# A change to a kernel

A Trainium2 kernel in raw Bass. Each change is traced through the code before it is run; then its result is given, and at the end why.

## The inputs

From the reference program:

~~~python
kernel_name = 'mk_xattn_ffn_d4_seqx_r8_a59b2f'
~~~

The reference program's inputs, by name, type and shape:

~~~text
x: float32 [32, 128, 128]
ctx_1024: float32 [32, 128, 128]
L0_xattn_Wg: float32 [128, 8]
L0_xattn_bg: float32 [8]
L0_xattn_W1: float32 [8, 128, 512]
L0_xattn_b1: float32 [8, 512]
L0_xattn_W2: float32 [8, 512, 128]
L0_xattn_b2: float32 [8, 128]
L0_ffn_centroids: float32 [8, 128]
L0_ffn_routing_bias: float32 [8]
L0_ffn_Wfc_r: float32 [8, 512, 128]
L0_ffn_Wproj_r: float32 [8, 128, 512]
L0_ffn_Wfc_sh: float32 [2, 512, 128]
L0_ffn_Wproj_sh: float32 [2, 128, 512]
L1_xattn_Wq: float32 [128, 128]
L1_xattn_bq: float32 [128]
L1_xattn_Wk: float32 [128, 128]
L1_xattn_bk: float32 [128]
L1_xattn_Wv: float32 [128, 128]
L1_xattn_bv: float32 [128]
L1_xattn_Wo: float32 [128, 128]
L1_xattn_bo: float32 [128]
L1_ffn_gate_w: float32 [8, 128]
L1_ffn_fc1_w: float32 [8, 512, 128]
L1_ffn_fc1_b: float32 [8, 1, 512]
L1_ffn_fc2_w: float32 [8, 512, 128]
L1_ffn_fc2_b: float32 [8, 1, 128]
L2_xattn_w_concat: float32 [128, 128]
L2_ffn_weight: float32 [128, 128]
L2_ffn_bias: float32 [128]
L3_xattn_Wq: float32 [16, 128, 8]
L3_xattn_Wk: float32 [16, 128, 8]
L3_xattn_Wv: float32 [16, 128, 8]
L3_xattn_Wo: float32 [128, 128]
L3_ffn_router_w: float32 [32, 128]
L3_ffn_router_bias: float32 [32]
L3_ffn_gate_w: float32 [32, 128, 128]
L3_ffn_up_w: float32 [32, 128, 128]
L3_ffn_down_w: float32 [32, 128, 128]
L3_ffn_sgate_w: float32 [512, 128]
L3_ffn_sup_w: float32 [512, 128]
L3_ffn_sdown_w: float32 [128, 512]
~~~

## The kernel

This version passes the check below. Parts that the changes do not touch are left out, as marked.

~~~python
from contextlib import ExitStack
import numpy as np
import concourse.bass as bass
from concourse import mybir
F32 = mybir.dt.float32
F32R = mybir.dt.float32r
BF16 = mybir.dt.bfloat16
F16 = mybir.dt.float16
FP8 = mybir.dt.float8e4
U32 = mybir.dt.uint32
I32 = mybir.dt.int32
ALU = mybir.AluOpType
ACT = mybir.ActivationFunctionType
AX = mybir.AxisListType
D = 128
TILES = 32
N = TILES * D
CH = 512
CHUNKS = N // CH
# ... lines 20 to 72 left out
def setup_phase(k, x, ctxT, router_w, router_b, logits, turned_bias):
    nc = k.nc
    with ExitStack() as here:
# ... lines 76 to 94 left out
        def _(sp):
# ... lines 96 to 110 left out
            sp.dma_start(k.X[:, :N // 2], x[:, :N // 2]).then_inc(k.x_loaded.sem, 16)
            sp.dma_start(k.X[:, N // 2:], x[:, N // 2:]).then_inc(k.x_loaded.sem, 16)
# ... lines 113 to 116 left out
        def _(pool):
            for s in (unit,):
                pool.nop().then_inc(s.sem, s.credit)
            made(pool, pool.memset(k.ident[:], 0.0))
            pool.affine_select(out=k.ident[:], in_=k.ident[:], compare_op=ALU.not_equal, fill=1.0,
# ... lines 122 to 151 left out
        def _(pe):
# ... lines 153 to 156 left out
            for n in range(2):
                last = pe.transpose(psb[:8, D * n:D * n + D], by_column[:, n], k.ident[:])
# ... lines 159 to 188 left out
def norm_phase(k, name, add_y=False, routed=0, add_xn=False, router=None, quant=None, rows=False, columns=True, send=0, top=0, arrives=None, pairs=PAIRS, groups=1, both=False, warm=None):
    nc = k.nc
    chunks_here = 2 * pairs
    tiles_here = chunks_here * TPC
    turns = bool(columns or router or quant)
    pairs_of = [range(g * pairs // groups, (g + 1) * pairs // groups) for g in range(groups)]
    with ExitStack() as here:
# ... lines 196 to 206 left out
        psa = [k.ps(f"{name}_psa{u}", here) for u in range(2)]
# ... lines 208 to 221 left out
        normed = k.counter("normed", pairs if both else chunks_here, slots=4)
        normed_too = k.counter("rawtaken", pairs * both)
# ... lines 224 to 286 left out
        def _(act):
# ... lines 288 to 290 left out
            if add_y:
                with act.Fori(0, pairs) as it:
                    for u in range(2):
                        c = it * 2 + u
                        act.wait_ge(returned.sem, returned.free(c))
                        act.sem_inc(k.passed, 1)
                        act.activation(ystage[:, u], k.Y[:, cols(c)], ACT.Copy).then_inc(staged.sem, 1)
            for c in range(chunks_here * bool(routed)):
                weigh_rows(k, act, got[:, c % FETCHED], brought[c % FETCHED], weighed, c, routed)
            def normalise(w):
                c = 2 * w + 1
                if not rows:
                    act.wait_ge(turned.sem, turned.free(c))
                for i in range(c * TPC, c * TPC + TPC):
                    last = act.activation(normal(2 * (w % 2) + 1, i % TPC, c), k.X[:, cols(i, D)], ACT.Identity,
                                          scale=rstd[:, i:i + 1], bias=shift[:, i:i + 1])
                last.then_inc(normed_too.sem, 1)
            for g, mine in enumerate(pairs_of):
                these = slice(2 * TPC * mine[0], 2 * TPC * (mine[-1] + 1))
                act.wait_ge(var_eps.sem, var_eps.done(g))
                act.activation(std[:, these], var[:, these], ACT.Sqrt).then_inc(rooted.sem, 1)
                if both:
                    act.wait_ge(inverted.sem, inverted.done(g))
                    act.wait_ge(shifts.sem, shifts.done(g))
                    for w in mine if not turns else mine[:1]:
                        normalise(w)
            if not turns:
                return
            for it in range(pairs):
                if both and it + 1 < pairs:
                    normalise(it + 1)
                for u in range(2):
                    c = it * 2 + u
                    act.wait_ge(turned.sem, turned.done(c))
                    if columns or quant:
                        act.wait_ge(low.sem, low.free(c))
                    if router:
                        act.wait_ge(scored.sem, scored.free(c))
                    act.activation(xs[:, u], psb[u][:], ACT.Copy).then_inc(taken.sem, 1)
                    if columns and not quant:
                        act.sem_inc(k.passed, 1)
                        act.activation(k.xn[:, 0, cols(c)], psb[u][:], ACT.Copy).then_inc(high.sem, 1)
                if quant:
                    for u in range(2):
                        c = it * 2 + u
                        act.wait_ge(scored.sem, scored.done(c))
                        act.wait_ge(kept.sem, kept.free(c))
                        act.activation(o16[:, u], psl[u][:], ACT.Copy).then_inc(rounded.sem, 1)
                    for u in range(2):
                        c = it * 2 + u
                        act.wait_ge(rounded.sem, rounded.done(c))
                        act.activation(k.Y[:, cols(c)], o16[:, u], ACT.Identity, bias=bq[:]).then_inc(kept.sem, 1)
        @block.tensor
        def _(pe):
            for s in (returned, turned, scored):
                pe.nop().then_inc(s.sem, s.credit)
            if turns:
                if add_y:
                    with pe.Fori(0, pairs) as it:
                        for u in range(2):
                            c = it * 2 + u
                            pe.wait_ge(staged.sem, staged.done(c))
                            pe.wait_ge(added.sem, added.free(c))
                            for t in range(TPC):
                                last = pe.transpose(psa[u][:, D * t:D * t + D], ystage[:, u, D * t:D * t + D], k.ident[:])
                            last.then_inc(returned.sem, 1)
                if warm:
                    behind, count = warm
                    if behind is not None:
                        pe.wait_ge(kept_mv.sem, kept_mv.done(behind))
                    for _ in range(count):
                        pe.matmul(psl[0][:], k.ident[:], k.xn[:, 0, :CH].bitcast(F32), start=True, stop=True)
                if n_loads:
                    pe.wait_ge(loaded.sem, loaded.done(n_loads - 1))
                if quant:
                    pe.wait_ge(wquant.sem, wquant.done(0))
                for i2 in range(pairs // 2):
                    for w in range(2):
                        for u in range(2):
                            c = i2 * 4 + (2 * w + u)
                            free = high if columns and not quant else taken
                            wait_normed(pe, c)
                            pe.wait_ge(free.sem, free.free(c))
# ... lines 374 to 379 stand in the diff
                                pe.wait_ge(taken.sem, taken.done(c))
                                pe.wait_ge(kept.sem, kept.free(c))
                                for t in range(TPC):
                                    last = pe.matmul(psl[u][:, E * t:E * t + E], xs[:, u, D * t:D * t + D], wr[:],
                                                     start=True, stop=True, skip_group_check=True)
                                last.then_inc(scored.sem, 1)
                            if quant:
                                pe.wait_ge(low.sem, low.done(c))
                                pe.wait_ge(rounded.sem, rounded.free(c))
                                pe.matmul(psl[u][:], wq[:], x16[:, u], start=True, stop=True).then_inc(scored.sem, 1)
        if add_xn:
            @block.gpsimd
            def _(pool):
                pool.nop().then_inc(xn_added.sem, xn_added.credit)
                for c in range(chunks_here):
                    wait_normed(pool, c)
                    here_x = k.X[:, cols(c)].rearrange("p (t d) -> p t d", d=D)
                    pool.tensor_tensor(here_x, here_x, k.rows[:, c * TPC:c * TPC + TPC, :D], ALU.add) \
                        .then_inc(xn_added.sem, 1)
                pool.wait_ge(xn_added.sem, xn_added.done(chunks_here - 1))
        if send:
            @block.gpsimd
            def _(pool):
                pool.wait_ge(k.blank.sem, k.blank.done(BLANKS_FIRST - 1))
                for c in range(-(-send // TPC)):
                    wait_normed(pool, c)
                    send_rows(k, pool, k.rows, top, k.early_rows.sem, range(c * TPC, min(send, c * TPC + TPC)))
        @block.vector
        def _(dve):
            for s in (added, stats, merged, kept_mv, var_eps, inverted, shifts, normed, low, wquant) + \
                    ((high,) if quant else (kept,)):
                dve.nop().then_inc(s.sem, s.credit)
            if n_loads:
                dve.wait_ge(loaded.sem, loaded.done(n_loads - 1))
            if arrives is not None:
                dve.wait_ge(arrives.sem, arrives.done(1))
            if quant:
                link(dve, dve.tensor_scalar(wf[:], wf[:], 448.0, -448.0, ALU.min, ALU.max))
                link(dve, dve.tensor_scalar(step[:].bitcast(U32), wf[:].bitcast(U32), 0x7F800000, None,
                                            ALU.bitwise_and))
                link(dve, dve.tensor_scalar(step[:], step[:], 2.0 ** -6, 1.5 * 2.0 ** 20, ALU.max, ALU.mult))
                link(dve, dve.tensor_tensor(wf[:], wf[:], step[:], ALU.add))
                dve.tensor_tensor(wq[:], wf[:], step[:], ALU.subtract).then_inc(wquant.sem, 1)
            def statistics(it):
                chunks = [(u, it * 2 + u) for u in range(2)]
                if add_y:
                    for u, c in chunks:
                        dve.wait_ge(returned.sem, returned.done(c))
                        dve.tensor_tensor(k.X[:, cols(c)], k.X[:, cols(c)], psa[u][:], ALU.add).then_inc(added.sem, 1)
                if routed:
                    add_rows(k, dve, got, weighed, added, chunks, routed)
                for u, c in chunks:
                    if add_y:
                        dve.wait_ge(added.sem, added.done(c))
                    if routed:
                        dve.wait_ge(added.sem, added.done(all_added(c)))
                    dve.wait_ge(merged.sem, merged.free(c))
                    for t in range(TPC):
                        last = dve.bn_stats(bst[:, u, t], k.X[:, bass.ds(c * CH + D * t, D)])
                    last.then_inc(stats.sem, 1)
                for u, c in chunks:
                    dve.wait_ge(stats.sem, stats.done(c))
                    dve.wait_ge(kept_mv.sem, kept_mv.free(c))
                    for t in range(TPC):
                        last = dve.bn_aggr(agg[:, u, t], bst[:, u, t])
                    last.then_inc(merged.sem, 1)
                for u, c in chunks:
                    dve.wait_ge(merged.sem, merged.done(c))
                    dve.tensor_copy(mv[:, cols(c, TPC * 2)], agg[:, u].rearrange("p t s -> p (t s)")) \
                        .then_inc(kept_mv.sem, 1)
            def roots(g):
                mine = pairs_of[g]
                these = slice(2 * TPC * mine[0], 2 * TPC * (mine[-1] + 1))
                both_of = mv[:].rearrange("p (t s) -> p t s", s=2)
                dve.wait_ge(kept_mv.sem, kept_mv.done(2 * mine[-1] + 1))
                dve.tensor_scalar(var[:, these], both_of[:, these, 1], EPS, None, ALU.add).then_inc(var_eps.sem, 1)
                dve.wait_ge(rooted.sem, rooted.done(g))
                dve.reciprocal(rstd[:, these], std[:, these]).then_inc(inverted.sem, 1)
                dve.wait_ge(inverted.sem, inverted.done(g))
                if both:
# ... lines 460 to 471 left out
            def split(w):
                chunks = [(u, 2 * w + u) for u in range(2)]
                for u, c in chunks:
# ... lines 475 to 481 left out
                    elif columns:
                        dve.wait_ge(high.sem, high.done(c))
                        dve.tensor_tensor(k.xn[:, 1, cols(c)], xs[:, u], k.xn[:, 0, cols(c)].bitcast(F32),
# ... lines 485 to 506 left out
            for w in range(pairs):
                if w + 1 < pairs:
# ... lines 509 to 517 left out
OUT_ROWS = TOP * N + 95 * 256
# ... lines 519 to 521 left out
def blank_source(k, part):
    return k.xn[:].rearrange("p s n -> p (s n)")[:, :BLANKS[part] * DW].bitcast(F32)
# ... lines 524 to 528 left out
def route_phase(k, name, E, top, logits, rule, blocks, size=CH, bias=None, cap=None, send=0, blank=False):
# ... lines 530 to 532 left out
    PARTS = N // size
    sort = E > 8
    tpb = size // D
    with ExitStack() as here:
# ... lines 537 to 545 left out
        before = k.sb(f"{name}_before", [128, 128], BF16, here)
# ... lines 547 to 603 left out
        def _(pool):
# ... lines 605 to 617 left out
            const(pool, pool.iota(k.ids[:, :blocks * tpb], [[D, blocks * tpb]], base=top * N, channel_multiplier=1))
# ... lines 619 to 661 left out
        def _(dve):
# ... lines 663 to 780 left out
            link(dve, dve.tensor_scalar(diag[:, 0], k.ident[:], tab[:, 0:1], None, ALU.mult))
            dve.tensor_scalar(diag[:, 1], k.ident[:], tab[:, 1:2], None, ALU.mult).then_inc(tabled.sem, 1)
# ... lines 783 to 789 left out
def moe_phase(k, name, kind, E, top, blocks, w_dram, bias=None, shared=0, fixed=0, sent_before=0, blank=False):
# ... lines 791 to 804 left out
    with ExitStack() as here:
# ... lines 806 to 907 left out
        def _(pe):
            def shared_up(t):
                n, c = t % shared, t // shared
                xh, xl = (k.xn[:, part, c * CH:c * CH + CH] for part in range(2))
# ... lines 912 to 931 left out
            def turn_back(o):
                pe.wait_ge(evac.sem, evac.done(o))
                pe.wait_ge(zout.sem, zout.free(o))
                for i in range(TPC):
                    last = pe.transpose(psz[:, D * i:D * i + D], ys[:, o % 2, D * i:D * i + D], k.ident[:])
# ... lines 937 to 948 left out
            def turn(b):
# ... lines 950 to 952 left out
                for i in range(TPB):
                    last = pe.transpose(pst[:, D * i:D * i + D], xr[:, b % ROWS_IN, i, :D], k.ident[:])
# ... lines 955 to 1088 left out
def gated_phase(k, name, E, top, w_dram, shared, router, logits, out):
# ... lines 1090 to 1102 left out
    with ExitStack() as here:
# ... lines 1104 to 1134 left out
        before = k.sb(f"{name}_before", [128, 128], BF16, here)
# ... lines 1136 to 1150 left out
        psa = [k.ps(f"{name}_psa{u}", here, (128, 2 * CH)) for u in range(2)]
        psb = [k.ps(f"{name}_psb{u}", here, (128, 2 * CH)) for u in range(2)]
        ps_in, ps_all, ps_tab = psa[0][:, :W], psa[1][:, :W], psb[0][:, :D]
        psu, psy, psz = psa, [b[:, :CH] for b in psb], psb[0][:, CH:]
        pst, psr = [b[:, :D] for b in psb], [b[:, CH:CH + D] for b in psb]
        psg, psh = [a[:, :UP] for a in psa], [a[:, CH:CH + D] for a in psa]
        psn, psl = [a[:, CH:] for a in psa], [psb[1][:, u * CH:u * CH + TPC * E] for u in range(2)]
# ... lines 1158 to 1281 left out
        def _(pe):
# ... lines 1283 to 1285 left out
            def turn_normal(m):
# ... lines 1287 to 1290 left out
                for t in range(TPC):
                    done = pe.transpose(psn[u][:, D * t:D * t + D], k.rows[:, c * TPC + t, :D], k.ident[:])
# ... lines 1293 to 1315 left out
            def up(t):
                n, c = t % shared, t // shared
                xh, xl = (k.xn[:, part, c * CH:c * CH + CH] for part in range(2))
# ... lines 1319 to 1332 left out
            def turn_back(o):
                pe.wait_ge(evac.sem, evac.done(o))
                pe.wait_ge(zout.sem, zout.free(o))
                for i in range(TPC):
                    done = pe.transpose(psz[:, D * i:D * i + D], ys[:, o % 2, D * i:D * i + D], k.ident[:])
# ... lines 1338 to 1355 left out
            def one(n, stage):
                if stage == "turn":
# ... lines 1358 to 1361 left out
                    pe.transpose(pst[n % 2], xr[:, n // 2 % XIN, n % 2], k.ident[:]).then_inc(turned.sem, 1)
# ... lines 1363 to 1369 left out
                elif stage == "back":
# ... lines 1371 to 1373 left out
                    pe.transpose(psh[n % 2], hrow[:, n % 3], k.ident[:]).then_inc(hturned.sem, 1)
# ... lines 1375 to 1393 left out
        def _(act):
# ... lines 1395 to 1406 left out
            for m, c in enumerate(late):
# ... lines 1408 to 1412 left out
                act.activation(k.xn[:, 0, cols(c)], psn[m % 2], ACT.Copy).then_inc(xhigh.sem, 1)
# ... lines 1414 to 1453 left out
        def _(dve):
# ... lines 1455 to 1457 left out
            def route(h):
# ... lines 1459 to 1501 left out
                dve.tensor_scalar(diag[:], k.ident[:], tab[:], None, ALU.mult).then_inc(tabled.sem, 1)
# ... lines 1503 to 1521 left out
            def split_x(m):
                c = late[m]
                dve.wait_ge(xhigh.sem, xhigh.done(m))
                dve.tensor_tensor(k.xn[:, 1, cols(c)], xs[:, m % 2], k.xn[:, 0, cols(c)].bitcast(F32), ALU.subtract) \
# ... lines 1526 to 1615 left out
def attention_phase(k, name, kind, w_q=None, w_k=None, w_v=None, w_o=None, b_q=None, b_k=None, b_v=None, b_o=None,
# ... lines 1617 to 1624 left out
    with ExitStack() as here:
# ... lines 1626 to 1718 left out
        def _(sp):
# ... lines 1720 to 1729 left out
            with sp.Fori(0, CHUNKS // 2) as i:
                for u in range(2):
# ... lines 1732 to 1741 left out
                    else:
# ... lines 1743 to 1746 left out
                        sp.dma_start(stat_rows[:, cols(c, 2 * CH)].rearrange("p (s q) -> p s q", s=2),
                                     k.xn[:, :, cols(c)].bitcast(F32)).then_inc(stat_out.sem, 16)
# ... lines 1749 to 1834 left out
        def _(pe):
# ... lines 1836 to 1840 left out
            def chunk_piece(i, u, q):
# ... lines 1842 to 1846 left out
                if q == 3:
                    pe.wait_ge(piece_out.sem, piece_out.done(i * 8 + (4 * u + 2)))
                    for t in range(TPC):
                        last = pe.transpose(psm[:, D * t:D * t + D], vtmp[:, D * t:D * t + D], k.ident[:])
# ... lines 1851 to 1854 left out
                if q < 2 and order[q] == 0:
                    xh, xl = (k.xn[:, part, cols(c)] for part in range(2))
# ... lines 1857 to 1859 left out
            def scores(i, j, g):
                u, b, half = (j // BPC) % 2, j % BPC, (j // 2) % 2
                if g == 0 and j == 0 and isinstance(i, int) and i == 0:
                    for _ in range(8):
                        pe.matmul(pss[GROUPS - 1][:], k.ident[:], k.xn[:, 0, :CH].bitcast(F32), start=True, stop=True)
# ... lines 1865 to 1874 left out
            def tpose(i, j, g):
# ... lines 1876 to 1878 left out
                for h in range(4):
                    last = pe.transpose(pst[g % 2][:, D * h:D * h + D], expd[:, g, D * h:D * h + D], k.ident[:])
# ... lines 1881 to 1897 left out
            def turn_raw(i, j):
                pe.wait_ge(rawtaken.sem, rawtaken.done(batch(i, j)))
                pe.wait_ge(xadded.sem, xadded.free(batch(i, j)))
                for o in range(2):
                    last = pe.transpose(psr[:, 2 * D + D * o:3 * D + D * o], oraw[:, j % 2, D * o:D * o + D], k.ident[:])
                last.then_inc(rawturned.sem, 1)
            def turn(i, j):
                pe.wait_ge(onorm.sem, onorm.done(batch(i, j)))
                pe.transpose(psr[:, :D], ost[:, j % 2], k.ident[:]).then_inc(oturned.sem, 1)
# ... lines 1907 to 2101 left out
def softmax_phase(k, name, w_q=None, w_k=None, w_v=None, w_o=None, ctx_tok=None):
# ... lines 2103 to 2110 left out
    with ExitStack() as here:
# ... lines 2112 to 2201 left out
        def _(sp):
# ... lines 2203 to 2208 left out
            def store_queries(c):
                sp.dma_start(stat_rows[:, cols(c, 2 * CH)].rearrange("p (s q) -> p s q", s=2),
                             k.xn[:, :, cols(c)].bitcast(F32)).then_inc(stat_out.sem, 16)
# ... lines 2212 to 2258 left out
        def _(pool):
# ... lines 2260 to 2275 left out
            def split(i, u, q):
# ... lines 2277 to 2282 left out
                else:
                    high, low = (k.xn[:, part, cols(c)] for part in range(2))
# ... lines 2285 to 2310 left out
        def _(pe):
            for s in (pieces, max_turned, fit, octets, values, rawturned, oturned, oproj):
                pe.nop().then_inc(s.sem, s.credit)
            def idle_products(count):
                for _ in range(count):
                    pe.matmul(psx[0][:], k.ident[:], k.X[:, :CH], start=True, stop=True)
# ... lines 2317 to 2321 left out
            def chunk_piece(i, u, q):
                c, n = chunk(i, u), piece(i, u, q)
                pe.wait_ge(piece_out.sem, piece_out.free(n))
                if q == TURN:
                    for t in range(TPC):
                        last = pe.transpose(psm[:, D * t:D * t + D], tmp[:, 1, D * t:D * t + D], k.ident[:])
# ... lines 2328 to 2331 left out
                if q == QUERIES:
                    xh, xl = (k.xn[:, part, cols(c)] for part in range(2))
# ... lines 2334 to 2344 left out
            def turn_max(i, j):
# ... lines 2346 to 2348 left out
                pe.matmul(psm[ROWS:, :D], mxs[:, j % 2].bitcast(F32), k.ident[:], start=True, stop=True) \
# ... lines 2350 to 2375 left out
            def turn_raw(i, j):
                pe.wait_ge(rawtaken.sem, rawtaken.done(batch(i, j)))
                pe.wait_ge(xadded.sem, xadded.free(batch(i, j)))
                for o in range(2):
                    last = pe.transpose(psr[:, 2 * D + D * o:3 * D + D * o], oraw[:, j % 2, D * o:D * o + D], k.ident[:])
                last.then_inc(rawturned.sem, 1)
            def turn(i, j):
                pe.wait_ge(onorm.sem, onorm.done(batch(i, j)))
                pe.transpose(psr[:, :D], ost[:, j % 2], k.ident[:]).then_inc(oturned.sem, 1)
# ... lines 2385 to 2560 left out
def network(nc, a, out):
    with ExitStack() as ctx, ExitStack() as early:
        k = Core(nc, ctx)
        k.X = k.sb("X", [128, N])
        k.rows = k.sb("Y", [128, TILES, DW])
        k.Y = k.rows[:].rearrange("p t w -> p (t w)")[:, :N]
        k.xn = k.sb("xn", [128, 2, N], F32R)
        k.scratch = k.sb("scratch", [128, N // 2])
        k.ident = k.sb("ident", [D, D])
# ... lines 2570 to 2579 left out
        k.mov_rows, k.stat_rows = (nc.dram_tensor(f"{s}_rows", (128, 2 * N), F32, kind="Internal").ap()
# ... lines 2581 to 2595 left out
        norm_phase(k, "n1", routed=2, add_xn=True, router=(a["L0f_cT"], None, 8, logits(8)), rows=True, warm=(3, 8))
# ... lines 2597 to 2600 left out
        norm_phase(k, "n3", router=(a["L1f_gT"], None, 8, logits(8)), rows=True, columns=False, both=True, warm=(1, 7))
        route_phase(k, "r3", 8, 2, logits(8), "softmax", blocks=32, size=256, cap=2 * N // 8, send=2)
# ... lines 2603 to 2608 left out
        norm_phase(k, "n7", router=(a["L3f_rT"], a["L3f_rb"], 32, logits(32)), rows=True, pairs=PAIRS // 2, warm=(None, 4))
        early.close()
        gated_phase(k, "m7", 32, 4, a["L3f_w"], 4, (a["L3f_rT"], a["L3f_rb"]), logits(32), out)
def _lay_out(v):
    v = {n: np.asarray(a) for n, a in v.items()}
    def tokens(x):
        return x.reshape(TILES, D, D).transpose(1, 0, 2).reshape(D, N)
# ... lines 2616 to 2635 left out
    laid = {
        "x": tokens(v["x"]), "ctxT": v["ctx_1024"].reshape(N, D).T, "ctx_tok": tokens(v["ctx_1024"]),
# ... lines 2638 to 2653 left out
def kernel(**inputs):
# ... lines 2655 to 2660 left out
    out = nc.dram_tensor("out_x", (D, N), F32, kind="ExternalOutput").ap()
# ... lines 2662 to 2665 left out
~~~

## The check

Each version is built for the chip and then run in the instruction-level simulator with its race detector on. The run must end, and the outputs must be finite and agree with the reference within bounds. A version can fail by a data race, a semaphore race, a deadlock, NaN or inf, wrong values, a read of memory that it has not written, or a refusal by the build. The simulator fills memory that was never written with NaN and refuses most reads of bytes that still belong to an earlier tile.

## Change 1, to the kernel above

~~~diff
--- before.py
+++ after.py
@@ -374,6 +374,9 @@
                             for t in range(TPC):
                                 last = pe.transpose(psb[u][:, D * t:D * t + D], normal(2 * w + u, t, c), k.ident[:])
                             last.then_inc(turned.sem, 1)
+                        if warm:
+                            for _ in range(2):
+                                pe.matmul(psa[0][:, :2 * D], k.ident[:], k.xn[:, 1, N - 2 * D:].bitcast(F32), start=True, stop=True)
                         for u in range(2):
                             c = i2 * 4 + (2 * w + u)
                             if router:
~~~

### Trace

1. The diff has one hunk, in `norm_phase`, in the `@block.tensor` function. After the transposes of chunks `u = 0, 1` and before the router products, `if warm:` adds two matmuls per pair. Stationary operand: `k.ident[:]`. Moving operand: `k.xn[:, 1, N - 2 * D:].bitcast(F32)`. Output: `psa[0][:, :2 * D]`. No semaphore, wait or allocation is added.

2. Which calls take it? Three printed ones do: `n1` with `warm=(3, 8)`, `n3` with `warm=(1, 7)`, and `n7` with `warm=(None, 4)`. With `range(pairs // 2)` times `range(2)` trips, `n1` adds 4 groups (8 chunks of `CH = 512`), and `n7` adds 2 (`pairs=PAIRS // 2`).

3. Are the operands legal? N = 32·128 = 4096, so the read covers columns 3840 to 4095 of part 1, 256 elements. `k.ident` is [128, 128] F32 and the bitcast makes the moving side F32 as well. The output is 256 fp32 = 1024 bytes, within one 2 KiB bank. The Trainium skill puts the limit at 512 fp32 output columns, and TensorE writes PSUM. Operands close as legal.

4. Does `psa[0]` collide with another engine? Its printed accessors are the transposes under `if add_y:` and DVE's `tensor_tensor(..., psa[u][:], ALU.add)`, also under `if add_y:`. None of `n1`, `n3`, `n7` passes `add_y`, so both are off. Both new products use `start=True` and nothing printed reads their result. PE to PE writes land in program order. No collision shows in the printed lines.

5. Who writes the bytes read? In `norm_phase`, part 1 is written by DVE in `split(w)`: `dve.tensor_tensor(k.xn[:, 1, cols(c)], xs[:, u], k.xn[:, 0, cols(c)].bitcast(F32), ...)`, under `elif columns:`. `n3` has `columns=False`, so that write is off. `n7` has chunks 0 to 3, columns 0 to 2047, disjoint from 3840 on. `n1` has `columns` at its default True and `quant=None`, so it writes chunks 0 to 7. Chunk 7 is columns 3584 to 4095, which contains the whole new read. Whether part 1 was filled before `n1` lies in an omitted call, so no unwritten-memory fault is claimed.

6. First trip of `n1`, i2 = 0, w = 0: PE transposes chunks 0 and 1, then reads columns 3840 to 4095. DVE writes chunks 0 and 1 next, which are disjoint. A middle trip, i2 = 1, w = 0, covers chunks 4 and 5, again disjoint. These reads also precede the chunk 7 transposes on PE. The Trainium skill states that MATMULs start and complete in program order, so `turned` for chunk 7 implies they ended. Those trips close.

7. Last trip, i2 = 1, w = 1: chunks 6 and 7. The chunk 7 transposes end with `last.then_inc(turned.sem, 1)`. ScalarE then passes `act.wait_ge(turned.sem, turned.done(c))`, copies into `xs[:, 1]` with `taken`, and copies into `k.xn[:, 0, cols(7)]` with `high`. DVE passes `dve.wait_ge(high.sem, high.done(c))` and writes part 1 of chunk 7. The new matmuls stand on PE after the increment of `turned` and carry no increment of their own. Nothing in that chain covers them.

8. Could another wait order them? ScalarE's `scored.free(c)` and `low.free(c)` are for buffer reuse by an earlier chunk; with two buffers, chunk 7 needs chunk 5, whose score products precede the last group on PE. The next PE increment behind the new group is `scored` for chunk 6. DVE would be ordered if it waited for that before its chunk 7 write. The printed wait directly before the write is `high.done(c)`; lines 475 to 481 and 485 to 506 are left out, so a wait on chunk 6's score there cannot be excluded, but none is printed.

9. Does the old warm group have the same hazard? It reads `k.xn[:, 0, :CH]` before every transpose of the phase, so the first `turned` follows it in PE completion order, and the write of chunk 0 follows `turned`. The old read closes by position; the new one sits on the other side of the increment.

10. The result of the products is unused, so values would not change; the fault is ordering. In `n1`, PE's read of `k.xn[:, 1, 3840:4096]` in the last trip and DVE's low-part write of chunk 7 have no printed order. The forecast is a data race on SBUF, reported at that pair; the remaining doubt is the omitted DVE lines.

Verdict before the run: it fails with a data race (chance of passing: 10 in 100).

### Result

The version read memory that it had not written, or went out of bounds.

~~~text
RuntimeError: Attempt to read data for sbuf tensor xn (id: 8) accessed memory that's uninitialized
~~~

## Trying a fix

The message says that SBUF tensor `xn` (id 8) was read where its bytes had never been written; it names no columns. The only read the change adds is `k.xn[:, 1, N - 2 * D:]`, columns 3840 to 4095 of part 1. In `n1` the printed writer of those bytes is DVE's `split` for chunk 7, after that chunk's transposes, while PE reads them from the first trip on. So the likely place is that first trip in `n1`, or a left-out call with `warm` before it. Moving the read to chunk 0 would meet later writes instead, and step 7's missing order also remains. The repair supplies an operand written before every phase and not rewritten: `k.ident[:]`, which the transposes already read. The old warm products precede the transposes and can stay.

~~~diff
--- before.py
+++ after.py
@@ -376,6 +376,6 @@
                             last.then_inc(turned.sem, 1)
                         if warm:
-                            for _ in range(2):
-                                pe.matmul(psa[0][:, :2 * D], k.ident[:], k.xn[:, 1, N - 2 * D:].bitcast(F32), start=True, stop=True)
+                            for _ in range(4):
+                                pe.matmul(psa[0][:, :D], k.ident[:], k.ident[:], start=True, stop=True)
                         for u in range(2):
                             c = i2 * 4 + (2 * w + u)
~~~

Both operands are now `k.ident`, written in `setup_phase` and only read in the printed phases, so neither unwritten bytes nor a race with DVE's low-part write remains. Four products of 128 columns stream the same 512 columns per pair as two of 256. The output stays in one bank and needs no space. The remaining risk is a left-out line that lets another buffer share `psa[0]`, which the first fault could have hidden; the printed users stand under `add_y`. Chance of passing: 86 in 100.

The patched version passed the check.

The pass confirms that no remaining read in the check meets unwritten bytes of `xn`; the patched version was not run on a chip. It does not show which call stopped the first run, nor that step 7's race would have been reported. The patch cures the fault by giving up `k.xn` as moving operand of the added products. The change's reads were not "only" `xn`: `k.ident[:]` was already stationary. Writing part 1's tail beforehand would leave step 7 open.

## Why change 1 failed

The rule, from the message: every byte that a matmul reads must have been written, even for a discarded product. A write that comes after the read does not count. Before the change the printed warm products read `k.xn[:, 0, :CH]`, which the passing kernel shows to be written by then. `blank_source` flattens `xn` and takes a prefix, so it reaches part 0 first; that this prefix supplied those bytes is likely, not shown.

The printed lines show no harm from this read beyond the failed check. No printed line in these phases reads `psa[0]` without `add_y`, so by the printed lines the operand's bytes do not reach an output.

The trace in hindsight. Step 5 went wrong. It saw that chunk 7 contains the read, then closed with "no unwritten-memory fault is claimed". Step 6 had the other half, "These reads also precede the chunk 7 transposes on PE", and used it only against a race. Together they show that `n1` cannot supply its own first read, so part 1 depended wholly on an earlier writer, and none was established. Step 10 then ranked an ordering fault of the last trip above an open question about the first.

The missing order in steps 7 and 8 stands as far as printed lines go, but no run reported it: the simulator stopped at the read. The patched version does not have it, because the added products no longer read `xn` and the printed phases leave `k.ident` unchanged after setup.

To carry over. When a warm-up matmul is added that reads a borrowed buffer, name the writer of that exact part and column range that comes before the first read of it. Settle this before looking for a race in the last trip.
